# A change to a kernel

A Trainium2 kernel in raw Bass. Each change is traced through the code before it is run; then its result is given, and at the end why.

## The inputs

From the reference program:

~~~python
kernel_name = 'mk_adj_preln_d4_adj_r2_2770e9'
~~~

The reference program's inputs, by name, type and shape:

~~~text
x: float32 [16, 512, 128]
adj: float32 [512, 512]
L0_gnn_alpha_train: float32 [512]
L0_gnn_w: float32 [128, 128]
L0_gnn_d: float32 [128]
L0_gnn_fc_in_w: float32 [128, 128]
L0_gnn_fc_in_b: float32 [128]
L1_gnn_W1: float32 [128, 128]
L1_gnn_b1: float32 [128]
L1_gnn_W2: float32 [128, 128]
L1_gnn_b2: float32 [128]
L2_gnn_W1: float32 [256, 128]
L2_gnn_b1: float32 [256]
L2_gnn_g1: float32 [256]
L2_gnn_be1: float32 [256]
L2_gnn_W2: float32 [128, 256]
L2_gnn_b2: float32 [128]
L2_gnn_g2: float32 [128]
L2_gnn_be2: float32 [128]
L3_gnn_Wg0: float32 [128, 128]
L3_gnn_bg0: float32 [128]
L3_gnn_Wg1: float32 [128, 128]
L3_gnn_bg1: float32 [128]
L3_gnn_Wih: float32 [4, 512, 128]
L3_gnn_Whh: float32 [4, 512, 128]
L3_gnn_bih: float32 [4, 512]
L3_gnn_bhh: float32 [4, 512]
~~~

## The kernel

This version passes the check below. Parts that the changes do not touch are left out, as marked.

~~~python
from contextlib import ExitStack, contextmanager
import numpy as np
import concourse.bass as bass
from concourse import mybir
F32 = mybir.dt.float32
U32 = mybir.dt.uint32
ALU = mybir.AluOpType
ACT = mybir.ActivationFunctionType
AX = mybir.AxisListType
ds = bass.ds
P = 128
NB = 16
N = 512
KB = N // P
D = 128
EULER = 8
# ... lines 17 to 21 left out
NEWTON = 8
# ... lines 23 to 28 left out
PANEL = 16
PANELS = N // PANEL
NS = 2 * PANEL
QUAD = 32
QUADS = P // QUAD
ROW = P + NS + 1
HEAT = ((512, 512),) * KB
def panel_rows(p):
    return range(max(1, p * PANEL), min((p + 1) * PANEL, N - 1))
LSTM_PLAN = [(p, {1: 1, 2: 2, 3: 2, 4: 4}[p], N // p) for p in range(1, SKIPS + 1)]
UNITS = sum(NB // nbt // 2 * p for p, nbt, _ in LSTM_PLAN)
# ... lines 40 to 43 left out
def gates_before(p):
    return sum(NB // nbt // 2 * gates_upto(q) for q, nbt, _ in LSTM_PLAN if q < p)
def parts_before(p):
    return sum(NB // nbt // 2 * 4 * (q - 1) for q, nbt, _ in LSTM_PLAN if q < p)
TILES = 8 + 4 * EULER
def tile_of(t):
    g, r = divmod(t, TILES)
    if r < 4:
# ... lines 52 to 57 stand in the diff
        self.gap, self.seen = 0, {}
    def at(self, key, r):
        while len(self.scalar[r]) > 0:
            r += 1
        self.scalar[r].append(key)
        self.seen[key] = r
# ... lines 64 to 73 stand in the diff
    last = ("fill", 0)
    for u in range(EULER):
        p.unit(("table", u), [[last]] * ((u + 1) // 3 + 1))
        last = ("table", u)
    p.unit(("out", 0), [[last]] * 4)
    last = ("out", 0)
    for u in range(EULER + 1):
        p.unit(("w", u), [[last]] * KB)
        last = ("w", u)
    first = 1
    for t in range(4 * TILES):
        g, k, j = tile_of(t)
        free = [("tile", t - 4)] if t >= 4 else [last]
        if k is None:
            if j == 0:
                for h in range(8):
                    first = p.at(("input", 8 * g + h), first) + 1
# ... lines 91 to 93 left out
        else:
            r = p.unit(("tile", t), [free] + [[("tile", t - j - 4 + mb)] for mb in range(KB)] + ([[]] if k == 0 else []))
            if k == 0:
                p.pool[r + 1].append(t)
# ... lines 98 to 103 stand in the diff
    return {TOP: (2, 2), TOP + 1: (1, 4)}.get(lv, (KB, 1))
COLS = {}
def _pack(name, n):
    COLS[name] = (sum(c for _, c in COLS.values()), n)
# ... lines 108 to 110 left out
NCOLS = sum(c for _, c in COLS.values())
class Chain:
    def __init__(self, eng, sem):
        self.eng, self.sem, self.n = eng, sem, 0
    def go(self, ins):
        ins.then_inc(self.sem, 1)
        self.n += 1
    def step(self, ins):
        self.go(ins)
        self.wait()
    def mark(self, ins):
        self.go(ins)
        return self.n
    def need(self, n):
        self.eng.wait_ge(self.sem, n)
# ... lines 126 to 138 left out
def build(nc, t, out):
    with ExitStack() as ctx:
        def sb(name, shape, dt=F32):
            return ctx.enter_context(nc.sbuf_tensor(name, shape, dt))
        def sem(name):
            return ctx.enter_context(nc.semaphore(name))
        X = sb("X", [P, NB, KB, D])
# ... lines 146 to 149 left out
        WK = sb("WK", [P, 2 * KB, N])
        A = WK[:, 0:KB, :]
        below = WK[:, KB:2 * KB, :]
        adjT = sb("adjT", [P, KB, N])
        ahT = sb("ahT", [P, KB, N])
        eye = sb("eye", [P, KB, N + 1])
        LT = sb("LT", [P, KB, N])
        V = sb("V", [P, KB, N])
# ... lines 158 to 160 left out
        ones = sb("ones", [P, P])
# ... lines 162 to 169 left out
        stat = sb("stat", [P, 2, NB, 6])
        lnst = sb("lnst", [P, NB * KB, 6])
        lnmv = sb("lnmv", [P, NB * KB, 2])
        lnc = sb("lnc", [P, 4, NB * KB])
# ... lines 174 to 191 stand in the diff
        WT = [sb(f"WT{u}", [P, KB, D])[:, :, :] for u in range(2)]
        rsrow = sb("rsrow", [P, N])
        bn = sb("bn", [P, 16])
        ps = ctx.enter_context(nc.psum_tensor("ps", [P, 8, 512], F32))
        Hf = H[:, :, :, :].rearrange("p b k d -> p (b k d)")
        def big(base, k):
            return base[:, k * KB * N:(k + 1) * KB * N].rearrange("p (k n) -> p k n", k=KB)
        DO, RR, TT, LE = (big(Hf, k) for k in range(4))
# ... lines 200 to 205 stand in the diff
        def blocks_of(row):
            return row.rearrange("p (c q t) -> p q c t", q=QUADS, t=QUAD)
        def four(x):
            return x.unsqueeze(2).broadcast_to([P, x.shape[1], QUADS])
        def a_column(k, r):
            c = r // P * QUAD + r % QUAD
            return AS[:, k:KB, r % P // QUAD, c]
        drow, erow_s = DO[:, 2, :], DO[:, 3, :]
# ... lines 214 to 220 left out
        B1 = XT_.rearrange("p k (b d) -> p (k b d)", d=D).rearrange("p (b k d) -> p b k d", b=4, k=KB)
# ... lines 222 to 226 left out
        def state(k):
            return B1 if k % 2 == 0 else B0
# ... lines 229 to 231 left out
        ident = same[:, 0, :]
        WihT = V[:, :, :]
        WhhT = QT[:, :, :]
        names = ("loaded", "lstm_loaded", "stored", "dchain", "achain", "pchain",
                 "ones_ready",
                 "pre_row", "pre_sqrt_in", "pre_sqrt_out", "pre_diag", "pre_row2",
# ... lines 238 to 245 stand in the diff
                 "wy_ps", "wy_sb", "w_ps", "w_sb", "back_ps", "back_done", "ut_ps", "ut_sb",
                 "agg_ps", "agg_sb", "h1_ps", "h1_sb", "o_ps", "o_sb", "l1_ps", "l1_done",
                 "c_agg_ps", "c_agg_sb", "c_y_ps", "c_y_seen", "bn1_in", "bn1_out",
                 "d_y_ps", "d_r_sb", "d_o_ps", "d_o_sb", "bn2_in", "bn2_out",
# ... lines 250 to 254 left out
        S = {n: sem(n) for n in names}
# ... lines 256 to 278 left out
        es = TMP[:, 0:4 * LEVELS]
        roots = TMP[:, 36:36 + 8 * LEVELS].rearrange("p (l c) -> p l c", l=LEVELS)
# ... lines 281 to 288 left out
        MU = [SOf[:, 48 + 4 * n:52 + 4 * n] for n in range(2)]
# ... lines 290 to 324 left out
        def _(sp):
# ... lines 326 to 329 left out
            for q in range(3):
                a, b = (0, 6, 11, 16)[q], (0, 6, 11, 16)[q + 1]
                sp.dma_start(X[:, a:b], t["x"][:, a:b]).then_inc(S["loaded"], 16)
# ... lines 333 to 337 left out
            for b in range(0, NB, 4):
                sp.wait_ge(S["out_ready"], b + 4)
                sp.dma_start(out[:, b:b + 4], X[:, b:b + 4]).then_inc(S["stored"], 16)
            sp.wait_ge(S["stored"], 16 * 4)
        @block.tensor
        def _(pe):
# ... lines 344 to 351 left out
            for k in range(2):
                pe.wait_ge(S["pre_diag"], k + 1)
                mm(ps[:, 1 + k, :], ones[:], (qrow, urow)[k][:], start=True, stop=True).then_inc(S["pre_row2"], 1)
            pe.wait_ge(S["pre_diag"], 3)
            mm(ps[:, 3, :], ones[:], qrow[:], start=True, stop=True).then_inc(S["pre_row2"], 1)
# ... lines 357 to 395 left out
            def tile_part(t, part):
                g, k, j = tile_of(t)
                bank = 4 + t % 4
                if part == 0:
                    if t >= 4:
                        pe.wait_ge(S["eu_sb"], t - 3)
# ... lines 402 to 410 left out
                last = {EULER: 0, 0: 1 + KB}.get(k, KB)
                if part == 0:
                    if k == EULER:
                        pe.wait_ge(S["eu_sb"], t - j)
                    for q in range(4):
                        m = mm(ps[:, bank, q * D:(q + 1) * D], x0T[:, q, j * P:(j + 1) * P],
                               W["fcT"] if k == EULER else G[:, k, :], start=(q == 0), stop=(part == last and q == 3), skip_group_check=True)
                elif part <= KB:
                    mb = part - 1
                    pe.wait_ge(S["eu_sb"], t - j - 4 + mb + 1)
                    m = mm(ps[:, bank, :], LT[:, mb, j * P:(j + 1) * P], state(k + 1)[:, :, mb, :],
                           start=False, stop=(part == last), skip_group_check=True)
                else:
                    m = mm(ps[:, bank, :], ident, w_of[EULER % 2][:, j, :].unsqueeze(1).broadcast_to([P, 4, D]),
                           start=False, stop=True, skip_group_check=True)
                if part == last:
                    m.then_inc(S["eu_ps"], 1)
# ... lines 428 to 434 stand in the diff
                    table_part(i, part)
                elif kind == "out":
                    out_part(part)
                elif kind == "w":
                    w_part(i, part)
                else:
                    tile_part(i, part)
            pe.wait_ge(S["lt_ready"], 1)
            def spread(tile, b, c):
# ... lines 444 to 472 stand in the diff
                pe.wait_ge(S["sit_sb"], p + 1)
                pe.wait_ge(S["sot_sb"], p + 1)
                for b in range(k, KB):
                    mm(ps[:, b, k * P:N], SOT[:, b * P:(b + 1) * P], SIT[:, k * P:N], start=True, stop=True)\
                        .then_inc(S["panel_ps"], 1)
# ... lines 478 to 483 stand in the diff
                if p < PANELS - 1:
# ... lines 485 to 491 stand in the diff
            def vectors_turned(lv):
                w = width(lv)
                pe.wait_ge(S["vx_ready"] if w < P else S["v_ready"], min(lv, LOCAL - 2) + 1 if w < P else lv + 1)
# ... lines 495 to 681 left out
            for p, nbt, nw in LSTM_PLAN:
                turns = NB // nbt // 2
                M = nbt * nw
# ... lines 685 to 704 left out
                base += turns * p
# ... lines 706 to 713 left out
        def _(pool):
# ... lines 715 to 720 left out
                    pool.wait_ge(used, i * 2 + 2)
            ch = Chain(pool, S["pchain"])
            go, step = ch.go, ch.step
# ... lines 724 to 730 stand in the diff
                if b < KB - 1:
# ... lines 732 to 748 stand in the diff
                if s2 is None:
                    step(g_.tensor_scalar(dst, a, s1, None, o1))
                else:
                    step(g_.tensor_scalar(dst, a, s1, s2, o1, o2))
            def merge(lv):
# ... lines 754 to 756 left out
                if lv > 0 and w // 2 < P:
# ... lines 758 to 761 left out
                    g_.tensor_tensor(MM[:, 2, :].rearrange("p (b n t) -> p b n t", b=KB, n=n),
                                     VVf[:, 0:KB * h].rearrange("p (b t) -> p b t", b=KB).unsqueeze(2).broadcast_to([P, KB, n, h]),
                                     same[:, lv, :].rearrange("p (n t) -> p n t", n=n).unsqueeze(1).broadcast_to([P, KB, n, h]),
                                     ALU.mult).then_inc(S["vx_ready"], 1)
                if lv < LEVELS - 1:
# ... lines 767 to 770 left out
                    to_rows(MMf, FR8, lv, g_.tensor_tensor).then_inc(S["fl_in"], 1)
# ... lines 772 to 777 left out
                scaled(a, a, TOL, ALU.mult)
                product(S8[:, 0:4], zk, zn)
                product(b, S8[:, 0:4], cn["gap0"])
                product(a, a, b, ALU.subtract)
                scaled(a, a, 0.0, ALU.is_ge)
# ... lines 783 to 786 left out
                g_.tensor_tensor(cn["sk"], a, cn["kept"], ALU.mult).then_inc(S["sign_out"], 1)
                for it in range(NEWTON):
                    mu, mu2 = MU[it % 2], MU[(it + 1) % 2]
                    pool.wait_ge(S["mu_ready"], NEWTON * lv + it + 1)
                    if it == 0:
                        scaled(K8[:, 0:4], cn["right"], 2e-5, ALU.mult, 1.0 - 1e-5, ALU.add)
                        scaled(K8[:, 4:8], cn["right"], 2e-5, ALU.mult, -1.0 - 1e-5, ALU.add)
                        g_.tensor_tensor(grid(LEf, lv), grid(LEf, lv), col_grid(cn["gap4"], lv), ALU.mult).then_inc(S["le_ready"], 1)
# ... lines 795 to 799 left out
                    g_.tensor_tensor(Q6[:, 3, :], Q6[:, 4, :], Q6[:, 5, :], ALU.mult).then_inc(S["pq_ready"], 1)
# ... lines 801 to 805 left out
                    g_.tensor_scalar(mu2, mu2, 0.5, None, ALU.mult).then_inc(S["br_ready"], 1)
# ... lines 807 to 809 left out
                to_rows(MMf, cn["gone"], lv, g_.tensor_tensor).then_inc(S["idg_ready"], 1)
# ... lines 811 to 827 left out
        def _(act):
# ... lines 829 to 832 left out
            def ln(k):
                ln_root(k)
                act.wait_ge(S["ln_in"], 2 * k + 2)
                for b in range(NB):
                    for nb in range(KB):
                        c = b * KB + nb
                        m = fn(H[:, b, nb, :], X[:, b, nb, :], ACT.Relu, bias=lnc[:, 3, c:c + 1],
                               scale=lnc[:, 2, c:c + 1])
# ... lines 841 to 845 left out
            def table_fill():
# ... lines 847 to 849 left out
                fn(ST[:, 0, D:D + 1], wcol["fcb"], ACT.Copy).then_inc(S["table_sb"], 1)
            def table_evict(t):
                act.wait_ge(S["table_ps"], t + 1)
                for a in range((t + 1) // 3 + 1):
                    k0, k1 = 3 * a, min(3 * a + 3, t + 2)
                    m = fn(ST[:, k0:k1, :].rearrange("p k e -> p (k e)"), ps[:, 4 + a, 0:(k1 - k0) * (D + 1)], ACT.Copy)
                m.then_inc(S["table_sb"], 1)
            def table_out():
                act.wait_ge(S["table_ps"], EULER + 1)
                fn(G[:, :, :].rearrange("p k e -> p (k e)"), ps[:, 4:6, :].rearrange("p a e -> p (a e)"), ACT.Copy)
                fn(urow[0:1, :], ps[0:1, 6, :], ACT.Copy)
                fn(qrow[0:1, :], ps[0:1, 7, :], ACT.Copy).then_inc(S["table_sb"], 1)
            table_fill()
            ln_root(0)
            def w_evict(u):
                act.wait_ge(S["w_tile_ps"], u + 1)
                fn(w_of[u % 2], ps[:, 4 + u % 2, :].rearrange("p (k d) -> p k d", k=KB), ACT.Copy).then_inc(S["w_tile_sb"], 1)
            def euler_input(i):
# ... lines 868 to 870 left out
                for nb in range(2 * h, 2 * h + 2):
                    c = (4 * g + q) * KB + nb
                    m = fn(B0[:, q, nb, :], X[:, 4 * g + q, nb, :], ACT.Relu, bias=lnc[:, 3, c:c + 1],
                           scale=lnc[:, 2, c:c + 1])
                m.then_inc(S["x0_ready"], 1)
            def euler_evict(t):
                g, k, j = tile_of(t)
                act.wait_ge(S["eu_ps"], t + 1)
                if k is None:
                    fn(x0T[:, j, :], ps[:, 4 + t % 4, :], ACT.Copy).then_inc(S["eu_sb"], 1)
                    return
                if k == EULER and j == 0 and g > 0:
                    act.wait_ge(S["x_added"], KB * g)
                fn(state(k)[:, :, j, :], ps[:, 4 + t % 4, :].rearrange("p (b d) -> p b d", b=4), ACT.Copy)\
                    .then_inc(S["eu_sb"], 1)
# ... lines 886 to 897 stand in the diff
                    elif kind == "out":
                        table_out()
                    elif kind == "w":
                        w_evict(i)
                    elif kind == "input":
# ... lines 903 to 908 stand in the diff
                    reflect(r, r % PANEL, r // P)
                if p < PANELS - 1:
                    k = (p + 1) * PANEL // P
                    act.wait_ge(S["sit_ps"], p + 1)
                    fn(SIT[:, k * P:N], ps[0:NS, 2, k * P:N], ACT.Copy).then_inc(S["sit_sb"], 1)
            def vectors_turned(lv):
                n = (1, 2, 4)[max(lv - TOP + 1, 0)]
                act.wait_ge(S["vt_ps"], lv + 1)
                if lv < TOP:
                    fn(MM[:, 3, :], ps[:, 2, :], ACT.Copy).then_inc(S["vt_sb"], 1)
                elif lv == TOP:
                    fn(MM[:, 2:4, :], ps[:, 2:4, :], ACT.Copy).then_inc(S["vt_sb"], 1)
                else:
                    fn(MM[:, :, :], ps[:, 0:4, :], ACT.Copy).then_inc(S["vt_sb"], 1)
            def vectors_update(lv):
                act.wait_ge(S["qn_ps"], lv + 1)
                if lv < TOP:
                    blocks16 = flat(QT[:, :, :]).rearrange("p (b n) -> p b n", n=P)[:, 0:16:5, :]
                    fn(blocks16, ps[:, 3, :].rearrange("p (b n) -> p b n", n=P), ACT.Copy).then_inc(S["qn_sb"], 1)
                else:
                    for a in range(2):
                        m = fn(QT[:, 2 * a:2 * a + 2, a * 2 * P:(a + 1) * 2 * P], ps[:, 2 + a, :].rearrange("p (r n) -> p r n", r=2), ACT.Copy)
                    m.then_inc(S["qn_sb"], 1)
            def merge(lv):
# ... lines 933 to 936 left out
                fn(zrow[:, 0:n], ps[:, 1, 0:n], ACT.Copy)
# ... lines 938 to 940 left out
                for it in range(NEWTON):
# ... lines 942 to 944 left out
                    fn(small("root"), small("disc"), ACT.Sqrt).then_inc(S["sqrt_ready"], 1)
                act.wait_ge(S["disc_ready"], lv * (NEWTON + 1) + NEWTON + 1)
                fn(small("root"), small("disc"), ACT.Sqrt).then_inc(S["sqrt_ready"], 1)
# ... lines 948 to 953 left out
            fn(U[:, :, :], ps[:, 0:4, :], ACT.Copy).then_inc(S["z_ready"], 1)
            act.wait_ge(S["x_added"], 4 * KB)
            with act.Fori(0, LOCAL) as l:
                act.wait_ge(S["y_ps"], l + 1)
                fn(XT_[:, 0:2, :], ps[:, 5:7, :], ACT.Copy).then_inc(S["y_sb"], 1)
            for n in range(KB):
                act.wait_ge(S["vtr_ps"], n + 1)
                fn(VTs, ps[:, 7, :], ACT.Copy).then_inc(S["vtr_sb"], 1)
                act.wait_ge(S["wy_ps"], n + 1)
                fn(urow[:], ps[:, 4, :], ACT.Copy).then_inc(S["wy_sb"], 1)
                act.wait_ge(S["w_ps"], n + 1)
                fn(qrow[:], ps[:, 5, :], ACT.Copy).then_inc(S["w_sb"], 1)
            act.wait_ge(S["ut_ps"], 1)
            fn(UT[:, :, :], ps[:, 0:4, :], ACT.Copy).then_inc(S["ut_sb"], 1)
            ln(1)
            with act.Fori(0, NB // 2) as i:
                for s in range(2):
                    act.wait_ge(S["agg_ps"], i * 2 + s + 1)
                    fn(AG[:, s, :], ps[:, 4 * s, :], ACT.Copy).then_inc(S["agg_sb"], 1)
# ... lines 973 to 984 left out
            with act.Fori(0, NB // 2) as i:
                for s in range(2):
                    act.wait_ge(S["d_y_ps"], i * 2 + s + 1)
                    for h in range(2):
                        fn(RL[:, 2 * s + h, :], ps[:, 4 * s + h, :], ACT.Relu, bias=bn[:, 8 + h:9 + h],
                           scale=bn[:, 6 + h:7 + h]).then_inc(S["d_r_sb"], 1)
# ... lines 991 to 993 left out
            with act.Fori(0, NB // 2) as i:
                for s in range(2):
                    fn(RL[:, s, :], H[:, ds(i * 2 + s, 1), :, :].rearrange("p o k d -> p (o k d)"), ACT.Identity,
                       bias=bn[:, 5:6], scale=bn[:, 4:5]).then_inc(S["e_sb"], 1)
                act.wait_ge(S["e_ps"], i * 2 + 2)
            ln(3)
            with act.Fori(0, NB // 2) as i:
                for s in range(2):
                    act.wait_ge(S["g_agg_ps"], i * 2 + s + 1)
                    fn(RL[:, s, :], ps[:, 4 * s, :], ACT.Copy).then_inc(S["g_agg_sb"], 1)
# ... lines 1004 to 1006 left out
                for s in range(2):
                    act.wait_ge(S["g_agg2_ps"], i * 2 + s + 1)
                    fn(RL[:, 2 + s, :], ps[:, 4 * s + 2, :], ACT.Copy).then_inc(S["g_agg2_sb"], 1)
# ... lines 1010 to 1015 left out
            for p, nbt, nw in LSTM_PLAN:
                turns, M = NB // nbt // 2, nbt * nw
# ... lines 1018 to 1032 left out
        def _(dve):
# ... lines 1034 to 1036 left out
            tt, ts_, stt = v.tensor_tensor, v.tensor_scalar, v.scalar_tensor_tensor
            def ttr(out, a, b, acc, scale=1.0, init=0.0):
                return v.tensor_tensor_reduce(out=out, in0=a, in1=b, scale=scale, scalar=init, op0=ALU.mult,
                                              op1=ALU.add, accum_out=acc)
            def ln(k):
# ... lines 1042 to 1047 left out
                ts_(lnc[:, 0, :], lnmv[:, :, 1], EPS, None, ALU.add).then_inc(S["ln_in"], 1)
                dve.wait_ge(S["ln_root"], k + 1)
                inv_root(lnc[:, 2, :], lnc[:, 0, :], lnc[:, 1, :], lnc[:, 3, :])
                stt(lnc[:, 3, :], lnmv[:, :, 0], -1.0, lnc[:, 2, :], ALU.mult, ALU.mult).then_inc(S["ln_in"], 1)
# ... lines 1052 to 1057 left out
            v.memset(ones[:], 1.0).then_inc(S["ones_ready"], 1)
# ... lines 1059 to 1084 left out
            for b in range(KB):
                go(stt(A[:, b, :], A[:, b, :], dinv[:, b:b + 1], ps[:, 1, :], ALU.mult, ALU.mult))
# ... lines 1087 to 1089 left out
            go(ts_(sm[:, 6, :], sm[:, 6, :], -1.0, None, ALU.add))
            step(ts_(A, A, -0.5, None, ALU.mult))
            for b in range(KB):
                for q in range(QUADS):
                    go(stt(AS[:, b, q, 0:P].rearrange("p (c t) -> p c t", t=QUAD), blocks_of(eye[:, b, 0:N])[:, q], sm[:, 6, b:b + 1],
                           blocks_of(A[:, b, :])[:, q], ALU.mult, ALU.add))
            step(tt(ahT[:, :, :], adjT[:, :, :], eye[:, :, 0:N], ALU.add))
            dve.wait_ge(S["pre_row2"], 2)
            for b in range(KB):
                go(stt(ahT[:, b, :], ahT[:, b, :], dinv2[:, b:b + 1], ps[:, 2, :], ALU.mult, ALU.mult))
            dve.wait_ge(S["alpha_sig"], 1)
            step(ts_(al[:], al[:], 0.5 * DT, None, ALU.mult))
            diagonal(qrow, al[:]).then_inc(S["pre_diag"], 1)
            step(tt(LT[:, :, :], adjT[:, :, :], eye[:, :, 0:N], ALU.subtract))
# ... lines 1104 to 1106 left out
            step(ts_(xcol[:, 0:1], wcol["d"], 0.0, 1.0, ALU.max, ALU.min))
            ts_(urow[:, 0:D], W["wT"], xcol[:, 0:1], None, ALU.mult).then_inc(S["m2_in"], 1)
            dve.wait_ge(S["m2_ps"], 1)
            step(ts_(W["M2"], ident, 1.0 - DT, None, ALU.mult))
            step(stt(W["M2"], ps[:, 4, 0:D], DT, W["M2"], ALU.mult, ALU.add))
            dve.wait_ge(S["pre_row"], 1)
            v.tensor_copy(rsrow[:], ps[:, 0, :]).then_inc(S["lt_ready"], 1)
# ... lines 1114 to 1121 stand in the diff
            go(v.tensor_reduce(pick[:], ident.rearrange("p (q t) -> p t q", t=QUAD), AX.X, ALU.add))
            step(tt(SI[:, :, :, 2], four(a_column(0, 0)), below[:, :, 0:1].broadcast_to([P, KB, QUADS]), ALU.mult))
            v.tensor_copy(tsc[:, 0:1], ones[:, 0:1]).then_inc(S["tri_zeroed"], 1)
            v.tensor_copy(tsc[:, 3:4], ones[:, 0:1]).then_inc(S["x_ready"], 1)
            dve.wait_ge(S["d0_ps"], 1)
# ... lines 1127 to 1213 stand in the diff
                k = (p + 1) * PANEL // P
                dve.wait_ge(S["sit_ps"], p + 1)
                dve.wait_ge(S["saved"], (p + 1) * PANEL - 1)
                go(v.tensor_copy(SI[:, k:KB, :, 0], SI[:, k:KB, :, NS]))
                dve.wait_ge(S["sot_ps"], p + 1)
                v.tensor_copy(SOT[:, k * P:N], ps[0:NS, 3, k * P:N]).then_inc(S["sot_sb"], 1)
                done = sum(KB - (q + 1) * PANEL // P for q in range(p))
                for b in range(k, KB):
                    dve.wait_ge(S["panel_ps"], done + b - k + 1)
                    m = tt(a_block(b, k), a_block(b, k), blocks_of(ps[:, b, k * P:N]), ALU.add)
                    if b == KB - 1:
                        m.then_inc(S["x_ready"], 1)
                    else:
# ... lines 1227 to 1250 stand in the diff
            step(tt(drow, drow, aerow, ALU.subtract))
            v.tensor_reduce(small("t2"), TT[:, 0, :].rearrange("p (b n) -> p b n", b=KB), AX.X, ALU.add).then_inc(S["es_in"], 1)
            step(tt(drow[:, 1:N], drow[:, 1:N], aerow[:, 0:N - 1], ALU.subtract))
            step(tt(TT[:, 1, :].rearrange("p (b n) -> p b n", b=KB), drow.rearrange("p (b n) -> p b n", b=KB),
                    ident.unsqueeze(1).broadcast_to([P, KB, P]), ALU.mult))
            step(v.tensor_reduce(small("D"), TT[:, 1, :].rearrange("p (b n) -> p b n", b=KB), AX.X, ALU.add))
            dve.wait_ge(S["dc_loaded"], 16)
            to_rows(DGf, small("D"), 0, tt).then_inc(S["rhs_ready"], 1)
            for a in range(2):
                m = P + a * 2 * P
                go(v.tensor_copy(es[:, 4 * TOP + 2 * a:4 * TOP + 2 * a + 2], erow_s[:, m - 1:m].broadcast_to([P, 2])))
            go(v.tensor_copy(es[:, 4 * TOP + 4:4 * TOP + 8], erow_s[:, N // 2 - 1:N // 2].broadcast_to([P, KB])))
# ... lines 1263 to 1268 left out
            step(stt(gaps, es, -1.0, es, ALU.mult, ALU.max))
            v.tensor_copy(roots[:, :, 0:4], gaps.rearrange("p (l c) -> p l c", l=LEVELS)).then_inc(S["tables_ready"], 1)
            step(ts_(gaps, gaps, 2.01, None, ALU.mult))
            step(ts_(es, es, 0.0, 2.0, ALU.is_le, ALU.mult))
            step(ts_(es, es, -1.0, None, ALU.add))
# ... lines 1274 to 1277 left out
            step(ts_(root9, root9, 1e-18, None, ALU.max))
            step(v.reciprocal(es9, root9))
            step(tt(es9, es9, rho9, ALU.mult))
            step(tt(root9, root9, es9, ALU.add))
            step(ts_(root9, root9, 0.5, None, ALU.mult))
            def merge(lv):
# ... lines 1284 to 1298 left out
                D_, Ds, gap, o = cn["D"], cn["Ds"], gaps[:, 4 * lv:4 * lv + 4], cn["Ds"]
# ... lines 1300 to 1346 left out
                if lv < TOP - 1:
                    step(tt(grid(TTf, lv), grid(RRf, lv), col_grid(cn["ub"], lv), ALU.is_equal))
                    step(tt(grid(TTf, lv), grid(TTf, lv), zs, ALU.mult))
                    v.tensor_reduce(cn["zn"], big_of(TTf, lv).rearrange("p (c t) -> p c t", t=w), AX.X, ALU.add).then_inc(S["sign_in"], 1)
# ... lines 1351 to 1376 left out
                tt(grid(DOf, lv), poles, col_grid(o, lv), ALU.subtract).then_inc(S["mu_ready"], 1)
# ... lines 1378 to 1383 left out
                for it in range(NEWTON):
                    mu, mu2 = MU[it % 2], MU[(it + 1) % 2]
# ... lines 1386 to 1411 left out
                    tt(QF[:, 1:3, :], QF[:, 1:3, :], pair(UU), ALU.subtract).then_inc(S["a_ready"], 1)
# ... lines 1413 to 1417 left out
                    ts_(cn["disc"], cn["disc"], 1e-34, None, ALU.max).then_inc(S["disc_ready"], 1)
# ... lines 1419 to 1437 left out
                mu = MU[NEWTON % 2]
# ... lines 1439 to 1455 left out
                ts_(cn["disc"], cn["disc"], 1e-34, None, ALU.max).then_inc(S["disc_ready"], 1)
# ... lines 1457 to 1487 left out
            v.tensor_copy(tsc[:, 14:15], ones[:, 0:1]).then_inc(S["tri_done"], 1)
# ... lines 1489 to 1504 left out
            with ch.loop(LOCAL) as l:
# ... lines 1506 to 1514 left out
                v.tensor_copy(tsc[:, 0:1], tsc[:, 1:2]).then_inc(S["x_upd"], 1)
# ... lines 1516 to 1521 left out
            dve.wait_ge(S["x_added"], 4 * KB)
            ln(1)
            with dve.Fori(0, NB // 2) as i:
# ... lines 1525 to 1528 left out
                for s in range(2):
                    dve.wait_ge(S["l1_ps"], i * 2 + s + 1)
                    xb = X[:, ds(i * 2 + s, 1), :, :].rearrange("p o k d -> p (o k d)")
                    tt(xb, xb, ps[:, 4 * s + 3, :], ALU.add).then_inc(S["l1_done"], 1)
# ... lines 1533 to 1546 left out
            ts_(bn[:, 2:4], var, EPS, None, ALU.add).then_inc(S["bn1_in"], 1)
# ... lines 1548 to 1563 left out
            ts_(bn[:, 1:2], bn[:, 11:12], EPS, None, ALU.add).then_inc(S["bn2_in"], 1)
# ... lines 1565 to 1571 left out
            with dve.Fori(0, NB // 2) as i:
                for s in range(2):
                    dve.wait_ge(S["e_ps"], i * 2 + s + 1)
                    xb = X[:, ds(i * 2 + s, 1), :, :].rearrange("p o k d -> p (o k d)")
                    tt(xb, xb, ps[:, 4 * s, :], ALU.add).then_inc(S["e_done"], 1)
# ... lines 1577 to 1580 left out
            for p, nbt, nw in LSTM_PLAN:
                turns, M = NB // nbt // 2, nbt * nw
# ... lines 1583 to 1608 left out
            with dve.Fori(0, NB // 2) as i:
                for s in range(2):
                    dve.wait_ge(S["out_ps"], i * 2 + s + 1)
                    xb = X[:, ds(i * 2 + s, 1), :, :].rearrange("p o k d -> p (o k d)")
                    tt(xb, xb, ps[:, 4 * s, :], ALU.add).then_inc(S["out_ready"], 1)
# ... lines 1614 to 1660 left out
~~~

## The check

Each version is built for the chip and then run in the instruction-level simulator with its race detector on. The run must end, and the outputs must be finite and agree with the reference within bounds. A version can fail by a data race, a semaphore race, a deadlock, NaN or inf, wrong values, a read of memory that it has not written, or a refusal by the build. The simulator fills memory that was never written with NaN and refuses most reads of bytes that still belong to an earlier tile. The race detector takes semaphore waits and drains, with what follows from them, as order. Queue order serves between TensorE's matmuls and transposes, except in the row-tile case below; on another engine it does not order a compute instruction's write after an earlier compute instruction's read, whatever the distance. It also counts as data races, when nothing orders them, two engines on one PSUM bank and 32-partition quadrant, reads included; two matmuls from different row tiles of one tiling mode into one bank and quadrant; and two Pool instructions in which different Q7 cores both read or both write the same 16 partitions, the cores being counted from each operand's start partition. A wait on an engine's compute instruction covers its earlier compute instructions. Most reads of SBUF or PSUM bytes last written under another tensor's name are refused, padding included.

## Change 1, to the kernel above

~~~diff
--- before.py
+++ after.py
@@ -52,6 +52,8 @@
         return g, None, r
     return g, EULER - (r - 4) // 4, r % 4
 REFLECTIONS = N - 2
+def pivots(r):
+    return r - r // PANEL
 class Gaps:
     def __init__(self):
         self.tensor, self.scalar, self.pool = {}, {r: [] for r in range(REFLECTIONS + 2)}, {r: [] for r in range(REFLECTIONS + 2)}
@@ -64,10 +66,10 @@
         return r
     def unit(self, key, parts):
         for part, needs in enumerate(parts):
-            g = max([self.gap] + [2 * self.seen[n] for n in needs])
+            g = max([self.gap] + [2 * self.seen[n] - 1 for n in needs])
             self.tensor[g] = key + (part,)
             self.gap = g + 1
-        return self.at(key, g // 2 + 1 if g % 2 == 0 else g // 2 + 2)
+        return self.at(key, g // 2 + 2)
 def plan_gaps():
     p = Gaps()
     p.at(("fill", 0), 0)
@@ -98,6 +100,7 @@
                 first = r + 1
     return p
 PLAN = plan_gaps()
+EULER_END = max(PLAN.seen.values())
 def width(lv):
     return 2 << lv
 def shape(lv):
@@ -174,18 +177,16 @@
         xcol = sb("xcol", [P, 4])
         tsc = sb("tsc", [P, 16])
         SO = sb("SO", [P, KB, NS])
-        E = sb("E", [P, KB, 2])
         TMP = sb("TMP", [P, 2 * KB * NS])
-        WG = sb("WG", [P, 2 * KB])
-        yv = sb("yv", [P, KB])
-        gv = sb("gv", [P, KB])
+        XYEG = sb("XYEG", [P, 2, KB, 4])
+        step2 = sb("step2", [P, KB, 2])
         xm = sb("xm", [P, KB])
         ymn = sb("ymn", [P, KB])
         sz = sb("sz", [P, KB])
-        jk = sb("jk", [P, 3, KB])
+        jk = sb("jk", [P, KB])
         pick = sb("pick", [P, QUAD])
         jq = sb("jq", [P, KB, QUAD])
-        dots = sb("dots", [P, 3])
+        dots = sb("dots", [P, 1])
         srow_u = sb("srow_u", [P, N])
         urow = sb("urow", [P, N])
         qrow = sb("qrow", [P, N])
@@ -200,6 +201,8 @@
         VV, DG_, MM, XT_ = (big(C[:, :], k) for k in range(4))
         z2row, zrow = DG_[:, 2, :], DG_[:, 3, :]
         VTs = XT_[:, 2, :]
+        ES = RR[:, 2:4, :].rearrange("p a n -> p (a n)").rearrange("p (n t) -> p n t", t=2)
+        above = TT
         SIT, SOT = VV[0:NS, 0, :], VV[0:NS, 1, :]
         AS = C[:, KB * N:KB * N + KB * QUADS * ROW].rearrange("p (b q c) -> p b q c", b=KB, q=QUADS)
         SI = AS[:, :, :, P:ROW]
@@ -238,8 +241,9 @@
                  "ln_in", "ln_out",
                  "m2_in", "m2_ps", "lt_ready", "tri_done", "table_in", "dc_loaded", "table_ps", "table_sb", "w_tile_ps", "w_tile_sb",
                  "x0_ready", "eu_ps", "eu_sb", "x_added",
-                 "tri_zeroed", "d0_ps", "x_ready", "e_ready", "xm_ready", "coef_ps", "norm_ready", "root_ready",
-                 "dots_in", "dots_ps", "u_ready", "scaled", "saved", "so_ready", "sit_ps", "sot_ps", "sit_sb", "sot_sb", "panel_ps",
+                 "tri_zeroed", "d0_ps", "x_ready", "e_ready", "xm_ready", "above_ready", "row_ps", "coef_ps", "norm_ready", "root_ready",
+                 "dots_in", "dots_ps", "y_ready", "beta_ready", "scale_ready", "zu_ready", "g_ps", "g_ready", "pivot_ps",
+                 "scaled", "saved", "so_done", "sit_ps", "sot_ps", "sit_sb", "sot_sb", "panel_ps",
                  "es_in", "es_ps", "qt_zero", "tables_ready", "rhs_ready", "row_ready", "z2_sb", "fl_in", "fl_ps", "f2_ready", "sign_in", "sign_out", "idg_ready",
                  "mu_ready", "pq_ready", "qf_ready", "a_ready", "abs_ready", "le_ready", "pm_ready", "lo_ready", "br_ready", "disc_ready", "sqrt_ready", "v_ready", "vx_ready", "vt_ps", "vt_sb",
                  "qn_ps", "qn_sb", "u_ps", "z_ready", "gram_ps", "gram_sb", "y_ps", "y_sb", "z2_ps", "x_upd", "vtr_ps", "vtr_sb",
@@ -428,7 +432,9 @@
             def pause(r, h):
                 piece = PLAN.tensor.get(2 * (r - 1) + h)
                 if piece is None:
-                    keep_clock(HEAT[r // P][h])
+                    if r > EULER_END:
+                        pe.wait_ge(S["eu_sb"], 4 * TILES)
+                        keep_clock(HEAT[r // P][h])
                     return
                 kind, i, part = piece
                 if kind == "table":
@@ -444,29 +450,43 @@
                 return tile[:, b, c:c + 1].broadcast_to([P, P])
             def keep_clock(n):
                 if n:
-                    mm(ps[:, 2, 0:n], ident, eye[:, 0, 0:n], start=True, stop=True)
+                    mm(ps[:, 7, 0:n], ident, eye[:, 0, 0:n], start=True, stop=True)
             def reflect(r, j, k):
                 n, c = 2 * j + 1, (KB - k) * QUAD
                 pe.wait_ge(S["x_ready"], r)
+                pe.wait_ge(S["e_ready"], r)
+                mm(ps[:, 0, c + n:c + n + 1], spread(XYEG[:, r % 2], k, 2), SI[:, k, 0, 2 * j:2 * j + 1],
+                   start=True, stop=True, skip_group_check=True)
+                if r > 1:
+                    pe.wait_ge(S["zu_ready"], r - 1)
                 for b in range(k, KB):
                     for q in range(QUADS):
-                        mm(ps[q * QUAD:(q + 1) * QUAD, 0, 0:c + n],
-                           SI[:, b, 0, 2 * j:2 * j + 1].broadcast_to([P, QUAD]), AS[:, b, q, k * QUAD:P + n],
-                           start=(b == k), stop=(b == KB - 1), skip_group_check=True)
+                        m = mm(ps[q * QUAD:(q + 1) * QUAD, 0, 0:c + n],
+                               SI[:, b, 0, 2 * j:2 * j + 1].broadcast_to([P, QUAD]), AS[:, b, q, k * QUAD:P + n],
+                               start=(b == k), stop=(b == KB - 1), skip_group_check=True)
+                m.then_inc(S["row_ps"], 1)
+                pause(r, 0)
+                pe.wait_ge(S["y_ready"], r)
+                pe.wait_ge(S["g_ready"], r)
+                mm(ps[:, 1, 1:3], spread(XYEG[:, r % 2], k, 2), XYEG[:, r % 2, k, 1:4:2], start=True, stop=True).then_inc(S["pivot_ps"], 1)
+                pe.wait_ge(S["dots_in"], r)
+                mm(ps[:, 3, 0:1], ones[:], dots[:], start=True, stop=True).then_inc(S["dots_ps"], 1)
+                pause(r, 1)
+                if (r + 1) % PANEL > 0 and r + 1 < N - 1:
+                    pivot_row(r + 1)
+            def pivot_row(r):
+                k, j = r // P, r % PANEL
+                if r > 1:
+                    pe.wait_ge(S["zu_ready"], r - 1)
                 pe.wait_ge(S["e_ready"], r)
-                mm(ps[:, 1, c:c + n], spread(E, k, j % 2), SI[:, k, 0, 0:n],
-                   start=True, stop=True).then_inc(S["coef_ps"], 1)
-                pause(r, 0)
-                pe.wait_ge(S["dots_in"], r)
-                mm(ps[:, 3, 0:3], ones[:], dots[:], start=True, stop=True).then_inc(S["dots_ps"], 1)
-                pause(r, 1)
+                mm(ps[:, 2, 0:2 * j], spread(XYEG[:, r % 2], k, 2), SI[:, k, 0, 0:2 * j], start=True, stop=True).then_inc(S["g_ps"], 1)
             def panel_update(p):
                 k = (p + 1) * PANEL // P
-                pe.wait_ge(S["u_ready"], (p + 1) * PANEL - 1)
+                pe.wait_ge(S["zu_ready"], (p + 1) * PANEL - 1)
                 for b in range(k, KB):
                     m = turn(ps[0:NS, 2, b * P:(b + 1) * P], SI[:, b, 0, 0:NS])
                 m.then_inc(S["sit_ps"], 1)
-                pe.wait_ge(S["so_ready"], p + 1)
+                pe.wait_ge(S["so_done"], (p + 1) * PANEL - 1)
                 for b in range(k, KB):
                     m = turn(ps[0:NS, 3, b * P:(b + 1) * P], SO[:, b, 0:NS])
                 m.then_inc(S["sot_ps"], 1)
@@ -478,6 +498,7 @@
             pe.wait_ge(S["tri_zeroed"], 1)
             mm(ps[:, 3, 0:1], ident[:, 0:1].broadcast_to([P, P]), AS[:, 0, 0, 0:1], start=True, stop=True)\
                 .then_inc(S["d0_ps"], 1)
+            pivot_row(1)
             for p in range(PANELS):
                 for r in panel_rows(p):
                     reflect(r, r % PANEL, r // P)
@@ -485,7 +506,8 @@
                     panel_update(p)
             pe.wait_ge(S["x_ready"], N - 1)
             pe.wait_ge(S["e_ready"], N - 1)
-            mm(ps[:, 1, QUAD:QUAD + NS - 1], spread(E, KB - 1, 1), SI[:, KB - 1, 0, 0:NS - 1],
+            pe.wait_ge(S["zu_ready"], N - 2)
+            mm(ps[:, 1, QUAD:QUAD + NS - 1], spread(XYEG[:, 1], KB - 1, 2), SI[:, KB - 1, 0, 0:NS - 1],
                start=True, stop=True).then_inc(S["coef_ps"], 1)
             pe.wait_ge(S["dots_in"], N - 1)
             mm(ps[:, 3, 0:1], ones[:], dots[:, 0:1], start=True, stop=True).then_inc(S["dots_ps"], 1)
@@ -724,7 +746,7 @@
             g_ = nc.gpsimd
             pool.wait_ge(S["loaded"], 16 * LOADS)
             g_.memset(x0T[:, :, :], 0.0).then_inc(S["table_in"], 1)
-            g_.tensor_copy(E[:, :, 1:2], eye[:, :, 1:2]).then_inc(S["e_ready"], 1)
+            g_.tensor_copy(XYEG[:, 1, :, 2:3], eye[:, :, 1:2]).then_inc(S["e_ready"], 1)
             for b in range(KB):
                 step(g_.memset(QT[:, b, :], 0.0))
                 m = g_.tensor_copy(QT[:, b, b * P:(b + 1) * P], ident)
@@ -732,17 +754,30 @@
                     go(m)
                 else:
                     m.then_inc(S["qt_zero"], 1)
+            g_.tensor_scalar(above, below, -1.0, None, ALU.mult).then_inc(S["above_ready"], 1)
+            def reflect(r, j, k):
+                this, after = XYEG[:, r % 2, k:KB, :], XYEG[:, (r + 1) % 2, k:KB, :]
+                uz4, turns = SI[:, k:KB, :, 2 * j:2 * j + 2], [P, KB - k, QUADS, 2]
+                pool.wait_ge(S["x_ready"], r)
+                g_.tensor_tensor(xm[:, k:KB].unsqueeze(2), SI[:, k:KB, 0, 2 * j:2 * j + 1], above[:, k:KB, r:r + 1], ALU.mult)\
+                    .then_inc(S["xm_ready"], 1)
+                g_.tensor_copy(after[:, :, 2:3], eye[:, k:KB, r + 1:r + 2]).then_inc(S["e_ready"], 1)
+                go(g_.tensor_copy(this[:, :, 0:1], SI[:, k:KB, 0, 2 * j:2 * j + 1]))
+                for t_ in PLAN.pool[r]:
+                    add_into_x(t_)
+                pool.wait_ge(S["beta_ready"], r)
+                pool.wait_ge(S["g_ready"], r)
+                step(g_.tensor_scalar(step2[:, k:KB, :], this[:, :, 2:4], tsc[:, 7:8], None, ALU.mult))
+                g_.tensor_tensor(uz4, step2[:, k:KB, :].unsqueeze(2).broadcast_to(turns), this[:, :, 0:2].unsqueeze(2).broadcast_to(turns), ALU.subtract)                    .then_inc(S["zu_ready"], 1)
+            def add_into_x(t_):
+                g, _, i = tile_of(t_)
+                pool.wait_ge(S["eu_sb"], t_ + 1)
+                xb = X[:, 4 * g:4 * g + 4, i, :]
+                g_.tensor_tensor(xb, xb, B1[:, :, i, :], ALU.add).then_inc(S["x_added"], 1)
+            pool.wait_ge(S["above_ready"], 1)
             for p in range(PANELS):
                 for r in panel_rows(p):
-                    k, j, c = r // P, r % PANEL, (r + 1) % 2
-                    pool.wait_ge(S["x_ready"], r)
-                    g_.tensor_tensor(xm[:, k:KB].unsqueeze(2), SI[:, k:KB, 0, 2 * j:2 * j + 1], below[:, k:KB, r:r + 1], ALU.mult)                        .then_inc(S["xm_ready"], 1)
-                    g_.tensor_copy(E[:, k:KB, c:c + 1], eye[:, k:KB, r + 1:r + 2]).then_inc(S["e_ready"], 1)
-                    for t_ in PLAN.pool[r]:
-                        g, _, i = tile_of(t_)
-                        pool.wait_ge(S["eu_sb"], t_ + 1)
-                        xb = X[:, 4 * g:4 * g + 4, i, :]
-                        g_.tensor_tensor(xb, xb, B1[:, :, i, :], ALU.add).then_inc(S["x_added"], 1)
+                    reflect(r, r % PANEL, r // P)
             def product(dst, a, b, o=ALU.mult):
                 step(g_.tensor_tensor(dst, a, b, o))
             def scaled(dst, a, s1, o1, s2=None, o2=None):
@@ -886,12 +921,6 @@
             def reflect(r, j, k):
                 act.wait_ge(S["norm_ready"], r)
                 fn(tsc[:, 1:2], tsc[:, 2:3], ACT.Sqrt).then_inc(S["root_ready"], 1)
-                act.wait_ge(S["u_ready"], r)
-                fn(sz[:, k:KB].unsqueeze(2), SI[:, k:KB, 0, 2 * j + 1:2 * j + 2], ACT.Copy, scale=tsc[:, 8:9])
-                fn(SO[:, k:KB, 2 * j + 1:2 * j + 2], SI[:, k:KB, 0, 2 * j:2 * j + 1], ACT.Copy, scale=tsc[:, 8:9])                    .then_inc(S["scaled"], 1)
-                fn(erow_s[:, r - 1:r], tsc[:, 7:8], ACT.Copy, scale=-1.0)
-                fn(srow_u[:, r - 1:r], tsc[:, 8:9], ACT.Copy, scale=-1.0)
-                fn(V[:, k:KB, r - 1:r], SI[:, k:KB, 0, 2 * j:2 * j + 1], ACT.Copy).then_inc(S["saved"], 1)
                 for kind, i in PLAN.scalar[r]:
                     if kind == "table":
                         table_evict(i)
@@ -903,6 +932,13 @@
                         euler_input(i)
                     else:
                         euler_evict(i)
+                act.wait_ge(S["zu_ready"], r)
+                act.wait_ge(S["scale_ready"], r)
+                fn(sz[:, k:KB].unsqueeze(2), SI[:, k:KB, 0, 2 * j + 1:2 * j + 2], ACT.Copy, scale=tsc[:, 8:9])
+                fn(SO[:, k:KB, 2 * j + 1:2 * j + 2], SI[:, k:KB, 0, 2 * j:2 * j + 1], ACT.Copy, scale=tsc[:, 8:9])\
+                    .then_inc(S["scaled"], 1)
+                fn(ES[:, r - 1, :], tsc[:, 7:9], ACT.Copy, scale=-1.0)
+                fn(V[:, k:KB, r - 1:r], SI[:, k:KB, 0, 2 * j:2 * j + 1], ACT.Copy).then_inc(S["saved"], 1)
             act.wait_ge(S["tri_zeroed"], 1)
             for p in range(PANELS):
                 for r in panel_rows(p):
@@ -1114,8 +1150,8 @@
             tt(lbias[:], wcol["bih"], wcol["bhh"], ALU.add).then_inc(S["lstm_bias"], 1)
             ln(0)
             go(v.memset(V[:], 0.0))
-            go(v.memset(srow_u[:], 1.0))
-            go(v.memset(erow_s, 0.0))
+            go(v.memset(ES[:, :, 0], 0.0))
+            go(v.memset(ES[:, :, 1], 1.0))
             go(v.memset(SI, 0.0))
             go(v.memset(SO[:], 0.0))
             ch.wait()
@@ -1127,87 +1163,82 @@
             go(v.tensor_copy(drow[:, 0:1], ps[:, 3, 0:1]))
             def column(tile, k, c):
                 return tile[:, k:KB, c:c + 1].rearrange("p b o -> p (b o)")
-            def corrections(j, vecs, k):
-                nv, nb, n, c = len(vecs), KB - k, 2 * j, (KB - k) * QUAD
-                out = TMP[:, 0:nv * nb * n].rearrange("p (v b c) -> p v b c", v=nv, b=nb)
-                so = SO[:, k:KB, 0:n].unsqueeze(1).broadcast_to([P, nv, nb, n])
-                co = ps[:, vecs[0]:vecs[-1] + 1, c:c + n].unsqueeze(2).broadcast_to([P, nv, nb, n])
-                return out, tt(out, so, co, ALU.mult)
-            def reduced(out, vecs, k):
-                nv, nb = len(vecs), KB - k
-                return v.tensor_reduce(WG[:, 0:nv * nb].rearrange("p (v b) -> p v b", v=nv), out, AX.X, ALU.add)
-            def reflect(p, r, j, k, prev):
-                nb, c, last = KB - k, (KB - k) * QUAD, j == PANEL - 1 and p < PANELS - 1
-                x, z, u4, z4, next4 = SI[:, k:KB, 0, 2 * j], SI[:, k:KB, 0, 2 * j + 1], *(SI[:, k:KB, :, 2 * j + n] for n in range(3))
-                e, a, mask = column(E, k, r % 2), a_column(k, r), column(below, k, r)
-                y, g, xb, yb, szv = yv[:, k:KB], gv[:, k:KB], xm[:, k:KB], ymn[:, k:KB], sz[:, k:KB]
-                n2, x1 = ps[:, 0, c + 2 * j:c + 2 * j + 1], ps[:, 1, c + 2 * j:c + 2 * j + 1]
-                xy, y1, g1 = ps[:, 3, 0:1], ps[:, 3, 1:2], ps[:, 3, 2:3]
-                root, nsq, sg, rc, c1, un, mu, ns, nu, sn, uy, cc, k2, tz, uz = (
-                    tsc[:, n:n + 1] for n in (1, 2, 3, 4, 5, 6, 7, 8, 9, 11, 12, 13, 14, 15, 10))
-                dve.wait_ge(S["coef_ps"], r)
+            def reflect(p, r, j, k):
+                nb, c, n, last = KB - k, (KB - k) * QUAD, 2 * j, j == PANEL - 1 and p < PANELS - 1
+                x, next4, mask = SI[:, k:KB, 0, 2 * j], SI[:, k:KB, :, 2 * j + 2], column(below, k, r)
+                y, xb, yb, szv = XYEG[:, r % 2, k:KB, 1], xm[:, k:KB], ymn[:, k:KB], sz[:, k:KB]
+                n2, x1 = ps[:, 0, c + n:c + n + 1], ps[:, 0, c + n + 1:c + n + 2]
+                xy, y1, g1 = ps[:, 3, 0:1], ps[:, 1, 1:2], ps[:, 1, 2:3]
+                root, nsq, sg, rc, c1, un, mu, ns, nu, uy, cc, k2, tz, uz = (
+                    tsc[:, i:i + 1] for i in (1, 2, 3, 4, 5, 6, 7, 8, 9, 12, 13, 14, 15, 10))
+                terms = TMP[:, 0:nb * (QUAD + n)].rearrange("p (b c) -> p b c", b=nb)
+                dve.wait_ge(S["row_ps"], r)
                 ts_(nsq, n2, 1e-33, None, ALU.add).then_inc(S["norm_ready"], 1)
-                if prev:
-                    ch.need(prev)
+                m_prod = ch.mark(tt(terms[:, :, 0:QUAD], ps[:, 0, 0:c].rearrange("p (b c) -> p b c", b=nb),
+                                    pick[:].unsqueeze(1).broadcast_to([P, nb, QUAD]), ALU.mult))
                 if j > 0:
-                    out, m = corrections(j, (0, 1), k)
-                    m_prod = ch.mark(m)
+                    if r > 1:
+                        dve.wait_ge(S["so_done"], r - 1)
+                    m_prod = ch.mark(tt(terms[:, :, QUAD:QUAD + n], SO[:, k:KB, 0:n],
+                                        ps[:, 0, c:c + n].unsqueeze(1).broadcast_to([P, nb, n]), ALU.mult))
                 go(ts_(sg, x1, 0.0, -0.5, ALU.is_lt, ALU.add))
-                if j > 0:
-                    ch.need(m_prod)
-                    m_red = ch.mark(reduced(out, (0, 1), k))
+                ch.need(m_prod)
+                v.tensor_reduce(y, terms, AX.X, ALU.add).then_inc(S["y_ready"], 1)
                 dve.wait_ge(S["root_ready"], r)
                 m_rc = ch.mark(v.reciprocal(rc, root))
-                if j > 0:
-                    ch.need(m_red)
-                for b in range(k, KB):
-                    o = (b - k) * QUAD
-                    m_y = ch.mark(ttr(jq[:, b, :], ps[:, 0, o:o + QUAD], pick[:], yv[:, b:b + 1],
-                                      init=WG[:, b - k:b - k + 1] if j > 0 else 0.0))
-                m_g = ch.mark(tt(g, a, WG[:, nb:2 * nb], ALU.add) if j > 0 else v.tensor_copy(g, a))
-                ch.need(m_y)
+                dve.wait_ge(S["y_ready"], r)
+                ttr(jk[:, k:KB], x, y, dots[:, 0:1]).then_inc(S["dots_in"], 1)
+                ch.need(m_rc)
                 m_c1 = ch.mark(stt(c1, rc, nsq, root, ALU.mult, ALU.add))
-                go(ttr(jk[:, 0, k:KB], x, y, dots[:, 0:1]))
-                ch.need(m_g)
-                go(ttr(jk[:, 1, k:KB], e, y, dots[:, 1:2]))
-                ttr(jk[:, 2, k:KB], e, g, dots[:, 2:3]).then_inc(S["dots_in"], 1)
                 if r > 1:
                     dve.wait_ge(S["saved"], r - 1)
                 ch.need(m_c1)
-                m_mu = ch.mark(tt(mu, c1, sg, ALU.mult))
-                ch.need(m_mu)
+                tt(mu, c1, sg, ALU.mult).then_inc(S["beta_ready"], 1)
+                dve.wait_ge(S["beta_ready"], r)
                 m_un = ch.mark(stt(un, x1, mu, mu, ALU.subtract, ALU.mult))
-                m_z = ch.mark(stt(z4, four(g), mu, four(y), ALU.mult, ALU.subtract))
                 ch.need(m_un)
-                m_s = ch.mark(v.reciprocal(tsc[:, 8:10], tsc[:, 6:8]))
-                dve.wait_ge(S["xm_ready"], r)
-                m_u = ch.mark(stt(u4, four(e), mu, u4, ALU.mult, ALU.subtract))
-                ch.need(m_s)
-                stt(sn, ns, -1.0, nu, ALU.mult, ALU.mult).then_inc(S["u_ready"], 1)
-                m_yb = ch.mark(stt(yb, y, nu, mask, ALU.mult, ALU.mult))
+                v.reciprocal(tsc[:, 8:10], tsc[:, 6:8]).then_inc(S["scale_ready"], 1)
+                dve.wait_ge(S["pivot_ps"], r)
+                m_tz = ch.mark(stt(tz, mu, g1, y1, ALU.mult, ALU.subtract))
                 dve.wait_ge(S["dots_ps"], r)
                 m_uy = ch.mark(stt(uy, mu, y1, xy, ALU.mult, ALU.subtract))
-                m_tz = ch.mark(stt(tz, mu, g1, y1, ALU.mult, ALU.subtract))
+                dve.wait_ge(S["scale_ready"], r)
+                m_yb = ch.mark(stt(yb, y, nu, mask, ALU.mult, ALU.mult))
                 ch.need(m_uy)
-                dve.wait_ge(S["u_ready"], r)
-                m_cc = ch.mark(tt(cc, uy, sn, ALU.mult))
+                m_cc = ch.mark(ts_(cc, uy, ns, nu, ALU.mult, ALU.mult))
+                dve.wait_ge(S["xm_ready"], r)
                 ch.need(m_cc)
                 m = stt(next4, four(xb), cc, four(yb), ALU.mult, ALU.add)
                 if last:
                     go(m)
                 else:
                     m.then_inc(S["x_ready"], 1)
+                ch.need(m_tz)
                 m_uz = ch.mark(stt(uz, tz, mu, uy, ALU.mult, ALU.subtract))
                 go(ts_(drow[:, r:r + 1], xy, nu, nu, ALU.mult, ALU.mult))
                 ch.need(m_uz)
                 m_k2 = ch.mark(ts_(k2, uz, ns, ns, ALU.mult, ALU.mult))
                 dve.wait_ge(S["scaled"], r)
                 ch.need(m_k2)
-                m = stt(column(SO, k, 2 * j), x, k2, szv, ALU.mult, ALU.add)
-                if last:
-                    m.then_inc(S["so_ready"], 1)
-                    return None
-                return ch.mark(m)
+                stt(column(SO, k, 2 * j), x, k2, szv, ALU.mult, ALU.add).then_inc(S["so_done"], 1)
+                if not last and r + 1 < N - 1:
+                    pivot_column(r + 1)
+            def pivot_column(r):
+                k, j = r // P, r % PANEL
+                a = AS[:, :, r % P // QUAD, r // P * QUAD + r % QUAD]
+                if j == 0:
+                    dve.wait_ge(S["x_ready"], r)
+                    v.tensor_copy(XYEG[:, r % 2, k:KB, 3], a_column(k, r)).then_inc(S["g_ready"], 1)
+                    return
+                if r > 1:
+                    dve.wait_ge(S["so_done"], r - 1)
+                dve.wait_ge(S["g_ps"], pivots(r))
+                for b in range(k, KB):
+                    m = ttr(jq[:, b, 0:2 * j], SO[:, b, 0:2 * j], ps[:, 2, 0:2 * j], XYEG[:, r % 2, b, 3:4], init=a[:, b:b + 1])
+                    if b < KB - 1:
+                        go(m)
+                    else:
+                        m.then_inc(S["g_ready"], 1)
             def a_block(b, k):
                 return AS[:, b, :, k * QUAD:P].rearrange("p q (c t) -> p q c t", t=QUAD)
             def panel_update(p):
@@ -1227,24 +1258,26 @@
                         go(m)
             for p in range(PANELS):
                 ch.restart()
-                prev = None
+                pivot_column(max(1, p * PANEL))
                 for r in panel_rows(p):
-                    prev = reflect(p, r, r % PANEL, r // P, prev)
+                    reflect(p, r, r % PANEL, r // P)
                 if p < PANELS - 1:
                     panel_update(p)
             ch.wait()
-            dve.wait_ge(S["coef_ps"], N - 1)
-            out, m = corrections(PANEL - 1, (1,), KB - 1)
-            step(m)
-            step(reduced(out, (1,), KB - 1))
-            step(tt(gv[:, KB - 1:KB], a_column(KB - 1, N - 1), WG[:, 0:1], ALU.add))
-            tt(dots[:, 0:1], gv[:, KB - 1:KB], E[:, KB - 1, 1:2], ALU.mult).then_inc(S["dots_in"], 1)
+            dve.wait_ge(S["coef_ps"], 1)
+            dve.wait_ge(S["so_done"], N - 2)
+            step(tt(TMP[:, 0:NS - 2], SO[:, KB - 1, 0:NS - 2], ps[:, 1, QUAD:QUAD + NS - 2], ALU.mult))
+            step(v.tensor_reduce(tsc[:, 10:11], TMP[:, 0:NS - 2], AX.X, ALU.add))
+            step(tt(XYEG[:, 1, KB - 1, 3:4], a_column(KB - 1, N - 1), tsc[:, 10:11], ALU.add))
+            tt(dots[:, 0:1], XYEG[:, 1, KB - 1, 3:4], XYEG[:, 1, KB - 1, 2:3], ALU.mult).then_inc(S["dots_in"], 1)
             dve.wait_ge(S["saved"], N - 2)
-            go(ts_(erow_s[:, N - 2:N - 1], ps[:, 1, QUAD + NS - 2:QUAD + NS - 1], -1.0, None, ALU.mult))
+            go(ts_(ES[:, N - 2, 0:1], ps[:, 1, QUAD + NS - 2:QUAD + NS - 1], -1.0, None, ALU.mult))
             dve.wait_ge(S["dots_ps"], N - 1)
             go(v.tensor_copy(drow[:, N - 1:N], ps[:, 3, 0:1]))
             aerow = RR[:, 0, :]
             ch.wait()
+            go(v.tensor_copy(srow_u[:], ES[:, :, 1]))
+            step(v.tensor_copy(erow_s, ES[:, :, 0]))
             step(stt(aerow, erow_s, -1.0, erow_s, ALU.mult, ALU.max))
             go(tt(TT[:, 0, :].rearrange("p (b n) -> p b n", b=KB), erow_s.rearrange("p (b n) -> p b n", b=KB),
                   ident.unsqueeze(1).broadcast_to([P, KB, P]), ALU.mult))
~~~

### Trace

1. The hunks in order.
   - `pivots(r)` is new. `Gaps.unit` now uses `2 * seen - 1` and `g // 2 + 2`. `EULER_END` is new.
   - SBUF: E, WG, yv and gv go; XYEG [P,2,KB,4] and step2 come. jk and dots shrink.
   - Aliases: ES lies in RR[:, 2:4] and `above` in TT.
   - Nine semaphore names come, u_ready goes, so_ready becomes so_done.
   - PE: keep_clock moves to bank 7, x1 to bank 0, y1/g1 to bank 1, pivot rows to bank 2, dots to bank 3 (one column).
   - Pool forms u and z. ACT does Euler events before its scaling. DVE is rewritten, with pivot_column. The tail uses ES.

2. Plan. Gap g is pause(r,h) with g = 2(r-1)+h. An eviction goes to round g//2+2 = r+1, after that round's `norm_ready`, so PE has passed pause(r). A consumer may sit at 2*seen-1, which is pause(seen,1). ACT's events there precede its `zu_ready` wait, so they need nothing from that pause.
   - For even g the delay to a dependent gap goes from 2 to 3, for odd g from 3 to 2.
   - About 57 table/out/w parts plus about 750 tile parts, with stalls, stay below 2*510 = 1020. Lines 91 to 103 are partly left out, so the exact end is not formed.

3. Does Pool's X add close a cycle? Pool adds at event+1 and waits `eu_sb` from the previous round. ACT's `x_added` wait for the next group's k=EULER tile comes after four transposed tiles, hence later. No cycle.

4. keep_clock into bank 7 waits `eu_sb` for 4*TILES = 160 and runs only for r > EULER_END. All evictions are in earlier rounds, so ACT is off the bank.

5. Bank 0. The x1 matmul writes column c+2j+1; the row matmuls write 0 to c+2j. DVE reads n2 at c+2j and x1 at c+2j+1. The row matmul's start clears has_written bits, not data, as the Trainium skill's PSUM page states, so x1 survives. The write at r+1 waits `x_ready`, whose increment follows DVE's last bank 0 read (`un`).

6. Banks 1 to 3. Bank 1 for r+1 waits `y_ready`, after tz and uy of r. Bank 3 waits `dots_in`, after drow's read of xy. Bank 2 for pivot_row(r+1) comes after PE waited `g_ready` r, so pivot_column(r) has read it. The panel turns into bank 2 follow the same wait, and bank 3 waits so_done, after drow. The products wait `sit_sb` and `sot_sb`. No collision.

7. Counts.
   - g_ps: pivot_row(1), then every r with r%16 > 0. r=1 gives 1; r=15 gives 15; r=17 gives 16 = 17-1; r=510 gives 510-31 = 479.
   - g_ready: pivot_column(1) before panel 0, r+1 inside panels, a copy at r=16,32,...; after r it is r. At r=510, `r + 1 < N - 1` is false.
   - e_ready ends at 511, and x_ready at 1+510 = 511. so_done and zu_ready reach 510. coef_ps is 1, and DVE now waits for 1.

8. A middle trip, r=20, j=4, k=0. PE x1 needs x_ready 20 and e_ready 20; the row needs zu_ready 19. DVE forms y, giving y_ready, then dots_in, then mu, giving beta_ready. Pool then needs only beta_ready and g_ready 20, already raised at the end of r=19. PE pivot_row(21) needs zu_ready 20; pivot_column(21) needs g_ps 20. ACT needs zu_ready 20 and scale_ready 20; DVE then waits scaled 20. No cycle.

9. Does Pool overwrite x too early? `uz4` writes SI columns 2j, 2j+1 after beta_ready, which covers DVE's x·y read and row_ps. Pool's copy of x is waited through `step`, which also covers xm. x·y precedes mu on DVE. The only late user of column 2j wants u: `stt(column(SO, k, 2 * j), x, k2, szv...)` after `scaled`.

10. XYEG reuse. Pool's e write for r+1 overwrites parity r-1. PE's read is covered by x_ready r, since DVE waited pivot_ps r-1; Pool's own read was stepped. Copying x over r-2's slot needs that `uz4` finished: x_ready r follows DVE's wait for scaled r-2, and ACT waited zu_ready r-2. Pool reading its own e passes e_ready, PE, row_ps, DVE and beta_ready. `y` and `g` writes are covered likewise.

11. step2 reuse: the old `uz4` is covered because row_ps r follows PE's zu_ready r-1. mu and ns are rewritten after saved r-1, which follows ACT's reads and zu_ready r-1. DVE's nu read in drow is covered by the later chain and so_done waits. sz is reused after beta_ready r, past the SO write of r-1.

12. DVE chain. `ch.need(m_prod)` covers both product writes. sg is before m_c1. `ch.need(m_cc)` covers yb. tz and uy are both waited before uz. TMP's largest use is 4*(32+30) = 248 of 256; jq uses 30 of 32 columns.

13. Values. above = -below makes xm negative, and cc = uy*ns*nu replaces uy*(-ns*nu); the product is the same. step2 minus (x,y) gives mu*e-x and mu*g-y, as before. g is column a plus the sum of SO times e·SI, with a as the initial value. ES holds -mu and -ns. Its last slots stay 0 and 1, copied to erow_s and srow_u after `ch.wait()`.

14. Operand rules. Pool touches only SBUF. tz and uy take one PSUM tensor plus a PSUM pointer scalar, which the VectorE input limit does not count. `uz4` has three free dimensions, and all its operands start at partition 0.

15. Panel edge r=15 to 16. No pivot_row(16). The copy waits x_ready 16, raised on block KB-1's update and so covering the earlier blocks. At r=128, k=1 and e_128 lies in block 1, written with k=0 at r=127. `ch.restart` is not shown; so_done of the last row is ordered through sot_ps.

16. Tail. e_511 lies in parity 1, block 3. Columns 0:31 land at QUAD, x at QUAD+30. Bank 1 is written after x_ready 511, past DVE's reads. TT is overwritten after xm_ready 510.

17. Unseen: other tenants of TT and RR[:, 2:4] before and during this phase (lines 206 to 226 and 1059 to 1084), who fills `below`, and the semaphore total with eight more. SBUF grows by about 24 bytes. No printed line conflicts.

18. Weighing: every printed count and reuse closes. The riskiest access is Pool's overwrite of x in SI, closed by `tt(mu, c1, sg, ALU.mult).then_inc(S["beta_ready"], 1)`, which follows the readers on PE and DVE, and by Pool's own `step`, which covers Pool's reads. The remaining risk is the hidden aliasing. The forecast is a pass.

Verdict before the run: it passes the check (chance of passing: 77 in 100).

### Result

The version passed the check. It also gave the right result on a Trainium2 chip.

## Why change 1 passed

A near version failed with a data race:

~~~text
PsumBankConflict: PSUM bank conflict (core 0): PE WRITE(ps) and the earlier Activation READ(ps) both use PSUM bank 7, partitions 0-31, and nothing orders them: the earlier instruction is Activation instruction #2411 and engine PE is only synchronized with Activation instructions through #2410.
Prior Instruction I-25079 : ACT Activation wait:S[eu_ps]>=160 out=[dt.float32@C_set+6528:[[8192, 128], [512, 4], [1, 128]]] in=[dt.float32@ps_set+3584:[[4096, 128], [1, 512]], 0, 1, 0] func=ActivationFunctionType.Copy  update:S[eu_sb]++1
[cut]
~~~

From that version to this one:

~~~diff
--- before.py
+++ after.py
@@ -434,4 +434,5 @@
                 if piece is None:
                     if r > EULER_END:
+                        pe.wait_ge(S["eu_sb"], 4 * TILES)
                         keep_clock(HEAT[r // P][h])
                     return
~~~

The place most easily broken is `keep_clock`, which now writes PSUM bank 7, the bank from which ACT evicts every fourth Euler tile. The guard `if r > EULER_END:` compares round numbers, and a round number gives PE no order against ACT. In round EULER_END, ACT runs the `Sqrt` (`root_ready`), then the eviction, then waits `zu_ready` and increments `scaled`. DVE increments `x_ready` before it waits `scaled`, and Pool's `zu_ready` follows `beta_ready` and `g_ready` of the round, which need from ACT only this round's `root_ready` and increments of earlier rounds. So PE reaches `pause(r, 0)` of the next round with nothing that follows the eviction. Its wait on `g_ready`, which would cover it through `scaled` and `so_done`, comes later.

The near version shows this. The read waits `S[eu_ps]>=160`, starts at ps+3584 = 7*512 (bank 7), and is instruction #2411, while PE is synchronized only through #2410, likely that `Sqrt`. `pe.wait_ge(S["eu_sb"], 4 * TILES)` closes it: TILES = 8 + 4*8 = 40, so it waits for 160, the increment of that same eviction.

The deciding rule, that two engines on one bank and quadrant need an order, is stated by the message and by the Trainium skill's PSUM page, which measured the collision on trn2.

The trace in hindsight. The forecast was right. Step 4 decided it: it named the `eu_sb` wait for 160, but rested the closing on a false reason, "All evictions are in earlier rounds, so ACT is off the bank". An earlier round does not order PE: at `pause(r, 0)` of the round after EULER_END PE has nothing later than ACT's `root_ready` of the previous round, as the near run shows. Step 9 is also false: "The only late user of column 2j wants u" omits ACT's copies from `SI` into `SO` and `V`, which wait `zu_ready`. The other counts hold on recount: 57 parts, 479 for `g_ps`, 248 of 256 columns, 24 bytes. "About 750 tile parts" in step 2 rests on left-out lines. The result settles the doubts of step 17 about aliasing and the semaphore total.

To carry over. When filler matmuls move to a PSUM bank that another engine evicts, and the eviction stands after the last of that engine's handshakes that PE has passed, check for a wait on the eviction's own semaphore; a later round number in the plan is not an order.
